# A change to a kernel

A Trainium2 kernel in raw Bass. Each change is traced through the code before it is run; then its result is given, and at the end why.

## The inputs

From the reference program:

~~~python
kernel_name = 'mk_seq_preln_d1_jaxref_r8_b95a69'
~~~

The reference program's inputs, by name, type and shape:

~~~text
L0_attn_x: float32 [4, 512, 128]
L0_attn_ln_g: float32 [128]
L0_attn_ln_b: float32 [128]
L0_attn_W_in: float32 [128, 512]
L0_attn_conv_w: float32 [256, 4]
L0_attn_conv_b: float32 [256]
L0_attn_W_xp: float32 [256, 40]
L0_attn_W_dt: float32 [8, 256]
L0_attn_b_dt: float32 [256]
L0_attn_A_log: float32 [256, 16]
L0_attn_D_param: float32 [256]
L0_attn_W_out: float32 [256, 128]
L0_attn_res_scale: float32 [1]
L0_ffn_t_emb: float32 [4, 128]
L0_ffn_sw1: float32 [128, 256]
L0_ffn_sb1: float32 [256]
L0_ffn_sw3: float32 [128, 256]
L0_ffn_sb3: float32 [256]
L0_ffn_sw2: float32 [256, 128]
L0_ffn_sb2: float32 [128]
L0_ffn_w1: float32 [8, 128, 128]
L0_ffn_b1: float32 [8, 128]
L0_ffn_w2: float32 [8, 128, 128]
L0_ffn_b2: float32 [8, 128]
~~~

## The kernel

This version passes the check below. Parts that the changes do not touch are left out, as marked.

~~~python
import concourse.bass as bass
from concourse import mybir
from contextlib import ExitStack
SEQS, T, D = 4, 512, 128
E, N, R, TAPS = 256, 16, 8, 4
HALF = 2
CH = T // 128
EXPERTS, CLASS = 8, T // 8
HID = 256
VECS = 2 + 5 * HALF + EXPERTS
VECS1 = 2 + 2 * HALF
EPS = 1e-5
KEEP = T + TAPS - 1
STATES = 2
RING = 4
WARM = 16
DECAYS, DRIVES, HCS, CS, BANKS = 8, 4, 3, 2, 4
LEAD = 2
AHEAD = 6
ROW_C, ROW_B, ROW_DT, ROWS, SPLIT = (0, 32, 64), 16, 96, 104, 96
FIRST = {
    "PE": [("warm", 0), ("cols", 0), ("tr1", 0), ("u0a", 0), ("u0b", 0), ("u1a", 0), ("u1b", 0), ("z0", 0), ("z1", 0),
           ("xd", 0), ("tr1_1", 0), ("dt", 0), ("tr1_2", 0), ("tr1_3", 0)],
    "ACT": [("cols", 0), ("xn", 0), ("tr1", 0), ("u0", 0), ("u1", 0), ("z0", 0), ("z1", 0), ("log_exp", 0), ("xd", 0),
            ("soft", 0)],
    "DVE": [("ln1", 0), ("weights", 0), ("cols", 0), ("ln1", 1), ("ln1", 2), ("ln1", 3), ("csel", 0), ("xres", 0),
            ("xn", 1), ("xn", 2), ("xn", 3), ("tr1_1", 0), ("mid", 0), ("tr1_2", 0), ("tr1_3", 0), ("soft", 0)],
    "POOL": [("fac1", 0), ("csel", 0), ("fac1", 1), ("rest", 0), ("low", 0)],
    "SP": [("b_out", 0)],
}
EARLY = {
    "PE": {8: ["cols2"], 9: ["bias"]},
    "DVE": {1: ["xres1"], 2: ["xres2"], 3: ["xres3"], 10: ["cols2"], 11: ["bias"]},
    "ACT": {}, "POOL": {}, "SP": {},
}
PROJ = {
    "PE": {0: ["u0a"], 1: ["u0b"], 2: ["u1a"], 3: ["u1b"], 5: ["z0", "z1"], 6: ["xd"], 7: ["dt"]},
    "ACT": {4: ["u0", "u1"], 6: ["z0", "z1"], 7: ["xd"], 8: ["relu", "exp"], 9: ["ln", "mid"]},
    "DVE": {9: ["cor"]},
    "POOL": {8: ["rest"], 10: ["sum"], 11: ["dt"], 12: ["wdt"], 13: ["low"]},
    "SP": {7: ["b_out"]},
}
FFN = {
    "PE": {0: ["y"], 4: ["wo"], 8: ["tr2"], 10: ["s0", "s1"], 11: ["g0", "g1"], 12: ["eu0", "eu1"], 13: ["fo0"],
# ... lines 45 to 47 left out
    "POOL": {1: ["gate"], 7: ["fac2"], 9: ["x1b"]},
    "SP": {21: ["store"]},
}
LOW_AFTER = next(n for n, steps in PROJ["POOL"].items() if "low" in steps)
OPENS = {"cols": ["cols"], "cols2": ["cols2"], "bias": ["bias"], "tr1": ["tr1"], "u0a": ["u0"], "u1a": ["u1"], "z0": ["z0"], "z1": ["z1"],
         "xd": ["xd"], "dt": ["dt0", "dt1"], "wo": ["wo"], "tr2": ["tr2"], "s0": ["s0"], "s1": ["s1"], "g0": ["g0"],
         "g1": ["g1"], "eu0": ["eu0"], "eu1": ["eu1"], "fo0": ["fo"], "bt": ["bt"]}
def order(engine):
    yield from FIRST[engine]
    for b in range(SEQS):
        for n in range(N):
            yield ("unit", b, n)
            if b == 0:
                yield from ((s, 0) for s in EARLY[engine].get(n, []))
            if b > 1:
                yield from ((s, b - 2) for s in FFN[engine].get(n + N, []))
            if b > 0:
                yield from ((s, b - 1) for s in FFN[engine].get(n, []))
            if b < SEQS - 1:
                yield from ((s, b + 1) for s in PROJ[engine].get(n, []))
    for n in range(2 * N):
        yield from ((s, SEQS - 2) for s in FFN[engine].get(n + N, []))
        yield from ((s, SEQS - 1) for s in FFN[engine].get(n, []))
def bank_uses():
    names = [(name, item[1]) for item in order("PE") if item[0] in OPENS for name in OPENS[item[0]]]
    return {name: u for u, name in enumerate(names)}
def experts_of(j):
    return [(11 * j + 7919 * k) % EXPERTS for k in range(2)]
def classes_of(e):
    return [next(j for j in range(8) if experts_of(j)[k] == e) for k in range(2)]
def build(nc, x, ln_g, ln_b, W_in, conv_w, conv_b, W_xp, W_dt, b_dt, A_log, D_param, W_out, res_scale,
          sw1, sb1, sw3, sb3, sw2, sb2, w1, b1, w2, b2, route, out):
    f32, bf16 = mybir.dt.float32, mybir.dt.bfloat16
    ALU, ACT = mybir.AluOpType, mybir.ActivationFunctionType
    USES = bank_uses()
    b_scratch = nc.dram_tensor("b_scratch", (SEQS, N, T), f32, kind="Internal").ap()
    with ExitStack() as ctx:
        def sb(name, shape, dt=f32):
            return ctx.enter_context(nc.sbuf_tensor(name, shape, dt))
        def ps(name, shape):
            return ctx.enter_context(nc.psum_tensor(name, shape, f32))
        def sem(name):
            return ctx.enter_context(nc.semaphore(name))
        ident = sb("ident", [128, 128])
        sel = sb("sel", [SPLIT, N])
        csel = sb("csel", [SPLIT, N, 128], bf16)
        vec_rows, vec_rows2 = sb("vec_rows", [VECS1, 128]), sb("vec_rows2", [VECS - VECS1, 128])
        cols = sb("cols", [128, VECS])
        g_col, b_col = cols[:, 0:1], cols[:, 1:2]
# ... lines 97 to 100 left out
        xp_in = sb("xp_in", [128, HALF, R + 2 * N])
        w_xp = sb("w_xp", [128, HALF, ROWS])
# ... lines 103 to 115 left out
        xnT = sb("xnT", [128, SEQS, KEEP])
        u2, gz = sb("u2", [128, 2, HALF, T]), sb("gz", [128, 2, HALF, T])
        small = sb("small", [ROWS, 2, T])
        cparts = sb("cparts", [SPLIT, 2, T], bf16)
        crest = sb("crest", [SPLIT, T])
        cmid = sb("cmid", [SPLIT, T], bf16)
        bexp, brelu, bln, bcor = (sb(n, [128, HALF, T]) for n in ("bexp", "brelu", "bln", "bcor"))
        dt, wdt = sb("dt", [128, 2, HALF, T]), sb("wdt", [128, 2, HALF, T])
        bbc = sb("bbc", [128, RING * STATES, T])
        decay = sb("decay", [128, DECAYS, T])
        drive = sb("drive", [128, DRIVES, HALF, T])
        h = sb("h", [128, 2, HALF, T])
        hc = sb("hc", [128, HCS, HALF, T])
        xn = hc[:, 0:2].rearrange("p r h t -> p (r h t)").rearrange("p (b c d) -> p b c d", b=SEQS, c=CH)
        yd, yg = sb("yd", [128, HALF, T]), sb("yg", [128, HALF, T])
        taps = yd[:, :, :].rearrange("p h t -> p (h t)").rearrange("p (e k) -> p e k", k=TAPS)
        w_e2 = yg[:, :, :].rearrange("p h t -> p (h t)").rearrange("p (e c) -> p e c", e=EXPERTS)
        x1, x1b = sb("x1", [128, CH, D]), sb("x1b", [128, CH, D])
        xn2, xT = sb("xn2", [128, CH, D]), sb("xT", [128, T])
        hs1, hs = sb("hs1", [128, HALF, T]), sb("hs", [128, HALF, T])
        he = sb("he", [128, EXPERTS, 2 * CLASS])
        fo = hs1[:, 0]
        res = sb("res", [128, 2, CH, D])
        cbc = [ps(f"cbc{i}", [128, T]) for i in range(CS)]
        yacc = ps("yacc", [128, HALF, T])
        bank = [ps(f"bank{i}", [128, T]) for i in range(BANKS)]
        early = [yacc[:, 0, :], yacc[:, 1, :], cbc[0][:, :]]
        x_in = [sem(f"x_in{b}") for b in range(SEQS)]
        in_vecs, in_vecs2, in_w_in, in_w_mid, in_w_scan, in_w_ffn = (
            sem(n) for n in ("in_vecs", "in_vecs2", "in_w_in", "in_w_mid", "in_w_scan", "in_w_ffn"))
        const_ok, pad_ok, conv_ok, xpz_ok, xpw_ok = (sem(n) for n in ("const_ok", "pad_ok", "conv_ok", "xpz_ok", "xpw_ok"))
        a_ok, aneg_ok, e2h_ok, bias_ok, cols_ok = (sem(n) for n in ("a_ok", "aneg_ok", "e2h_ok", "bias_ok", "cols_ok"))
        cols2_ok, sel_ok, early_ok = (sem(n) for n in ("cols2_ok", "sel_ok", "early_ok"))
        stat1_ok, mv1_ok, fac1_ok, facr_ok, stat2_ok, mv2_ok, fac2_ok = (
            sem(n) for n in ("stat1_ok", "mv1_ok", "fac1_ok", "facr_ok", "stat2_ok", "mv2_ok", "fac2_ok"))
        pool_chain = sem("pool_chain")
        xn_ok, xres_ok, xnT_ok, u2_ok, gz_ok = (sem(n) for n in ("xn_ok", "xres_ok", "xnT_ok", "u2_ok", "gz_ok"))
        small_ok, hi_ok, rest_ok, mid_ok, low_ok = (sem(n) for n in ("small_ok", "hi_ok", "rest_ok", "mid_ok", "low_ok"))
        b_out = sem("b_out")
        bbc_in = [sem(f"bbc_in{i}") for i in range(RING)]
        babs_ok, brelu_ok, bexp_ok, bln_ok = (sem(n) for n in ("babs_ok", "brelu_ok", "bexp_ok", "bln_ok"))
        bcor_ok, bcor2_ok, bsum_ok, dt_ok, wdt_ok = (sem(n) for n in ("bcor_ok", "bcor2_ok", "bsum_ok", "dt_ok", "wdt_ok"))
        filled = sem("filled")
        freed = [sem(f"freed{i}") for i in range(BANKS)]
        decay_ok, drive_ok, scan_ok, hc_ok, cbc_ok, yacc_ok = (
            sem(n) for n in ("decay_ok", "drive_ok", "scan_ok", "hc_ok", "cbc_ok", "yacc_ok"))
        yd_ok, yg_ok, x1_ok, x1b_ok, xn2_ok, xT_ok = (sem(n) for n in ("yd_ok", "yg_ok", "x1_ok", "x1b_ok", "xn2_ok", "xT_ok"))
        hs1_ok, hs_ok, he_ok, fo_ok, res_ok = (sem(n) for n in ("hs1_ok", "hs_ok", "he_ok", "fo_ok", "res_ok"))
        stored = sem("stored")
        def tokens(v):
            return v.rearrange("(i c jj) d -> jj i c d", c=CH, jj=2)
        def softplus_end(eng, on, s, b, hfs=slice(0, HALF)):
            halves, done = hfs.stop - hfs.start, 2 * b + hfs.stop
            if s == "sum":
                eng.wait_ge(bcor2_ok, done)
                eng.wait_ge(brelu_ok, done)
                on.tensor_tensor(out=brelu[:, hfs, :], in0=brelu[:, hfs, :], in1=bcor[:, hfs, :],
                                 op=ALU.add).then_inc(bsum_ok, halves)
            elif s == "dt":
                eng.wait_ge(bln_ok, done)
                eng.wait_ge(bsum_ok, done)
                on.tensor_tensor(out=dt[:, b % 2, hfs], in0=bln[:, hfs, :], in1=brelu[:, hfs, :],
                                 op=ALU.add).then_inc(dt_ok, halves)
            else:
                eng.wait_ge(dt_ok, done)
                if b == 0:
                    eng.wait_ge(u2_ok, 2)
                on.tensor_tensor(out=wdt[:, b % 2, hfs], in0=dt[:, b % 2, hfs], in1=u2[:, b % 2, hfs],
                                 op=ALU.mult).then_inc(wdt_ok, halves)
        def second_part(eng, copy, b):
            eng.wait_ge(rest_ok, b + 1)
            copy(cparts[32:64, b % 2], crest[32:64, :]).then_inc(mid_ok, 1)
            copy(cmid[64:96, :], crest[64:96, :]).then_inc(mid_ok, 1)
        def gate(eng, on, b):
            eng.wait_ge(yd_ok, 2 * (b + 1))
            if b == 0:
                eng.wait_ge(e2h_ok, 1)
            if b >= 1:
                eng.wait_ge(x1_ok, b)
            on.tensor_tensor(out=yg[:, :, :], in0=yd[:, :, :], in1=gz[:, b % 2], op=ALU.mult).then_inc(yg_ok, 1)
        def drives(g):
            return g + 2
        block = ctx.enter_context(nc.Block())
        @block.sync
        def _(sp):
# ... lines 201 to 213 left out
            sp.dma_start(w_out[:, :, :], W_out.rearrange("(h p) d -> p h d", p=128)).then_inc(in_w_ffn, 16)
            sp.dma_start(w_s1[:, :], sw1).then_inc(in_w_ffn, 16)
            sp.dma_start(w_s3[:, :], sw3).then_inc(in_w_ffn, 16)
            sp.dma_start(w_s2[:, :, :], sw2.rearrange("(h p) d -> p h d", p=128)).then_inc(in_w_ffn, 16)
            sp.dma_start(w_e1[:, :, :], w1.rearrange("e c h -> c e h")).then_inc(in_w_ffn, 16)
            sp.dma_start(w_e2, w2.rearrange("e h c -> h e c")).then_inc(in_w_ffn, 16)
            sp.dma_start(rs_col[:, :], res_scale.partition_broadcast(128)).then_inc(in_w_ffn, 16)
            def load_b(g):
                b, n = divmod(g, N)
                if g >= RING * STATES:
                    sp.wait_ge(drive_ok, drives(g + STATES - RING * STATES - 1))
                at = g % (RING * STATES)
                sp.dma_start(bbc[:, at:at + STATES, :].rearrange("p n t -> p (n t)"),
                             b_scratch[b, n:n + STATES, :].rearrange("n t -> (n t)").partition_broadcast(128))\
                  .then_inc(bbc_in[g // STATES % RING], 16)
            for item in order("SP"):
                if item[0] == "unit":
                    g = N * item[1] + item[2] + AHEAD
                    if g % STATES == 0 and g < N * SEQS:
                        load_b(g)
                if item[0] == "b_out":
                    b = item[1]
                    sp.wait_ge(small_ok, b + 1)
                    sp.dma_start(b_scratch[b], small[ROW_B:ROW_B + N, b % 2, :]).then_inc(b_out, 16)
                    sp.wait_ge(b_out, 16 * (b + 1))
                    if b == 0:
                        for g in range(0, AHEAD, STATES):
                            load_b(g)
                if item[0] == "store":
                    b = item[1]
                    sp.wait_ge(res_ok, b + 1)
                    for jj in range(2):
                        sp.dma_start(tokens(out[b])[jj], res[64 * jj:64 * jj + 64, b % 2]).then_inc(stored, 16)
            sp.wait_ge(stored, 32 * SEQS)
        @block.gpsimd
        def _(pool):
            chain, tt = [0], nc.gpsimd.tensor_tensor
            def link(ins):
                chain[0] += 1
                ins.then_inc(pool_chain, 1)
                pool.wait_ge(pool_chain, chain[0])
# ... lines 255 to 265 left out
            def factors(mv, seqs, k):
                f = [tiny[:, k + i, seqs, :] for i in range(8)]
                link(tt(out=f[0], in0=mv[:, seqs, :, 1], in1=k_eps[:, seqs, :], op=ALU.add))
                link(tt(out=f[1], in0=f[0], in1=k_mhalf[:, seqs, :], op=ALU.pow))
                link(tt(out=f[2], in0=mv[:, seqs, :, 0], in1=k_mone[:, seqs, :], op=ALU.mult))
                return f
            def unit(g):
                b, n = divmod(g, N)
                if n == 0:
                    pool.wait_ge(wdt_ok, 2 * (b + 1))
                if g % STATES == 0:
                    pool.wait_ge(bbc_in[g // STATES % RING], 16 * (g // STATES // RING + 1))
                if g >= DRIVES:
                    pool.wait_ge(scan_ok, 2 * (g - DRIVES + 1))
                nc.gpsimd.tensor_tensor(out=drive[:, g % DRIVES], in0=wdt[:, b % 2],
                                        in1=bbc[:, g % (RING * STATES), :].unsqueeze(1).broadcast_to([128, HALF, T]),
                                        op=ALU.mult).then_inc(drive_ok, 1)
            for item in order("POOL"):
                s, b = item[0], item[1]
                if s == "unit":
                    g = N * b + item[2]
                    if g == 0:
                        pool.wait_ge(bbc_in[0], 16)
                        for hf in range(HALF):
                            pool.wait_ge(wdt_ok, hf + 1)
                            nc.gpsimd.tensor_tensor(out=drive[:, 0, hf], in0=wdt[:, 0, hf], in1=bbc[:, 0, :],
                                                    op=ALU.mult).then_inc(drive_ok, 1)
                        for ahead in range(1, LEAD):
                            unit(ahead)
                    if g + LEAD < N * SEQS:
                        unit(g + LEAD)
                elif s == "csel":
                    link(nc.gpsimd.memset(sel[:, :], 0.0))
                    for q in ROW_C:
                        ins = nc.gpsimd.affine_select(out=sel[:, :], in_=sel[:, :], compare_op=ALU.not_equal,
                                                      fill=1.0, base=-q, pattern=[[-1, N]], channel_multiplier=1)
                        if q == ROW_C[-1]:
                            ins.then_inc(sel_ok, 1)
                        else:
                            link(ins)
                elif s == "fac1":
                    seqs = slice(0, 1) if b == 0 else slice(1, SEQS)
                    pool.wait_ge(mv1_ok, CH if b == 0 else CH * SEQS)
                    f = factors(mv1, seqs, 0)
                    link(tt(out=f[3], in0=f[1], in1=f[1], op=ALU.mult))
# ... lines 311 to 313 left out
                    link(tt(out=f[7], in0=f[6], in1=f[1], op=ALU.mult))
                    tt(out=tiny[:, 12, seqs, :], in0=f[7], in1=f[2], op=ALU.mult).then_inc(fac1_ok, 1)
                    tt(out=tiny[:, 13, seqs, :], in0=f[1], in1=k_one[:, seqs, :], op=ALU.add)
                    tt(out=tiny[:, 14, seqs, :], in0=f[1], in1=f[2], op=ALU.mult).then_inc(facr_ok, 1)
                elif s == "rest":
                    pool.wait_ge(hi_ok, b + 1)
                    tt(out=crest[:, :], in0=small[0:SPLIT, b % 2], in1=cparts[:, b % 2],
                       op=ALU.subtract).then_inc(rest_ok, 1)
                elif s == "low":
                    pool.wait_ge(rest_ok, b + 1)
                    if b > 0:
                        pool.wait_ge(drive_ok, drives(N * (b - 1) + LOW_AFTER + LEAD))
                    pool.wait_ge(mid_ok, 2 * (b + 1))
                    tt(out=cparts[64:96, b % 2], in0=crest[64:96, :], in1=cmid[64:96, :],
                       op=ALU.subtract).then_inc(low_ok, 1)
                    pool.wait_ge(low_ok, b + 1)
                elif s in ("sum", "dt", "wdt") and b > 0:
                    softplus_end(pool, nc.gpsimd, s, b)
                elif s == "gate" and b < SEQS - 1:
                    gate(pool, nc.gpsimd, b)
                elif s == "fac2":
                    pool.wait_ge(mv2_ok, CH * (b + 1))
                    f = factors(mv2, slice(b, b + 1), 8)
                    tt(out=f[3], in0=f[1], in1=f[2], op=ALU.mult).then_inc(fac2_ok, 1)
# ... lines 338 to 344 left out
        def _(act):
# ... lines 346 to 350 left out
            def full(step, b):
                u = USES[step, b]
                act.wait_ge(filled, u + 1)
                return bank[u % BANKS], u % BANKS
            def log_exp():
                nc.scalar.preload_act_table_set("natural_log_exp_and_others")
            def decays(g):
                b, n = divmod(g, N)
                for hf in range(HALF):
                    if n == 0:
                        act.wait_ge(dt_ok, 2 * b + hf + 1)
                    r = 2 * g + hf
                    if r >= DECAYS:
                        act.wait_ge(scan_ok, r - DECAYS + 1)
                    fn(decay[:, r % DECAYS, :], dt[:, b % 2, hf, :], ACT.Exp,
                       scale=a_neg[:, hf, n:n + 1]).then_inc(decay_ok, 1)
            for item in order("ACT"):
                s, b = item[0], item[1]
# ... lines 369 to 414 left out
                elif s == "xd":
                    m, k = full(s, b)
                    fn(small[:, b % 2], m[0:ROWS, :], ACT.Identity).then_inc(small_ok, 1)
                    act.wait_ge(small_ok, b + 1)
                    act.sem_inc(freed[k], 1)
                    fn(cparts[:, b % 2], small[0:SPLIT, b % 2], ACT.Identity).then_inc(hi_ok, 1)
                elif s == "mid":
                    second_part(act, nc.scalar.copy, b)
                elif s in ("soft", "relu", "exp", "ln"):
                    for hfs in ([slice(0, 1), slice(1, 2)] if b == 0 else [slice(0, HALF)]):
                        halves, done = hfs.stop - hfs.start, 2 * b + hfs.stop
# ... lines 426 to 474 left out
        def _(pe):
            mm = nc.tensor.matmul
            def take(step, b):
                u = USES[step, b]
                if u >= BANKS:
                    pe.wait_ge(freed[u % BANKS], u // BANKS)
                return bank[u % BANKS]
            def accumulate(g):
                b, n = divmod(g, N)
                pe.wait_ge(hc_ok, g + 1)
                if n == 0 and b >= 1:
                    pe.wait_ge(yd_ok, 2 * b)
                for hf in range(HALF):
                    ins = mm(yacc[:, hf, :], ident[:, :], hc[:, g % HCS, hf], start=(n == 0), stop=(n == N - 1))
                ins.then_inc(yacc_ok, 1)
            def broadcast(g):
                b, n = divmod(g, N)
                if n == 0:
                    pe.wait_ge(low_ok, b + 1)
                    pe.wait_ge(mid_ok, 2 * (b + 1))
                if g >= CS:
                    pe.wait_ge(hc_ok, g - CS + 1)
                mm(cbc[g % CS][:, :], csel[:, n, :], cparts[:, b % 2], start=True, stop=True).then_inc(cbc_ok, 1)
            for item in order("PE"):
                s, b = item[0], item[1]
                if s == "unit":
                    n = item[2]
                    g = N * b + n
                    if g == 0:
                        pe.wait_ge(const_ok, 2)
                        pe.wait_ge(xnT_ok, SEQS)
                        broadcast(0)
                    if g + 1 < N * SEQS:
                        broadcast(g + 1)
                    if n >= 1:
                        accumulate(g - 1)
                elif s == "warm":
                    pe.wait_ge(const_ok, 1)
                    for i in range(WARM):
                        mm(cbc[1][:, 0:128], ident[:, :], ident[:, :], start=True, stop=True)
                elif s == "cols":
                    pe.wait_ge(in_vecs, 16 * 4)
                    nc.tensor.transpose(take(s, b)[:, 0:VECS1], vec_rows[:, :], ident[0:VECS1, 0:VECS1]).then_inc(filled, 1)
                elif s == "cols2":
                    pe.wait_ge(in_vecs2, 16 * 4)
                    rows = VECS - VECS1
                    nc.tensor.transpose(take(s, b)[:, 0:rows], vec_rows2[:, :], ident[0:rows, 0:rows]).then_inc(filled, 1)
# ... lines 522 to 554 left out
                elif s in ("z0", "z1"):
                    m = take(s, b)
                    hf = int(s[1])
                    mm(m[:, :], w_in[:, E + hf * 128:E + (hf + 1) * 128], xnT[:, b, TAPS - 1:],
                       start=True, stop=True).then_inc(filled, 1)
                elif s == "xd":
                    m = take(s, b)
                    if b == 0:
                        pe.wait_ge(xpw_ok, 9 + 1)
                    pe.wait_ge(u2_ok, 2 * (b + 1))
                    for hf in range(HALF):
                        ins = mm(m[0:ROWS, :], w_xp[:, hf, :], u2[:, b % 2, hf], start=(hf == 0), stop=(hf == 1))
                    ins.then_inc(filled, 1)
                elif s == "dt":
                    pe.wait_ge(small_ok, b + 1)
                    for hf in range(HALF):
                        m = take(f"dt{hf}", b)
# ... lines 572 to 626 left out
        def _(dve):
            v = nc.vector
            def full(step, b):
                u = USES[step, b]
                dve.wait_ge(filled, u + 1)
                return bank[u % BANKS], u % BANKS
            def stats(src, stat, mv, stat_ok, mv_ok, b):
                for c in range(CH):
                    v.bn_stats(out=stat[:, b, c, :], in_=src[:, c, :]).then_inc(stat_ok, 1)
                for c in range(CH):
                    dve.wait_ge(stat_ok, CH * b + c + 1)
                    v.bn_aggr(out=mv[:, b, c, :], in_=stat[:, b, c, :]).then_inc(mv_ok, 1)
            def correction(b, hfs=slice(0, HALF)):
                halves, done = hfs.stop - hfs.start, 2 * b + hfs.stop
                dve.wait_ge(bexp_ok, done)
                v.tensor_scalar(bcor[:, hfs, :], bexp[:, hfs, :], 1.0, 1.0, ALU.add, ALU.subtract).then_inc(bcor_ok, halves)
                dve.wait_ge(bcor_ok, done)
                v.tensor_tensor(out=bcor[:, hfs, :], in0=bexp[:, hfs, :], in1=bcor[:, hfs, :],
                                op=ALU.subtract).then_inc(bcor2_ok, halves)
            v.memset(w_xp[:, :, :], 0.0).then_inc(xpz_ok, 1)
            for item in order("DVE"):
                s, b = item[0], item[1]
                if s == "unit":
                    n = item[2]
                    g = N * b + n
                    if g > 0:
                        dve.wait_ge(drive_ok, drives(g))
                    for hf in range(HALF):
                        r = 2 * g + hf
                        dve.wait_ge(decay_ok, r + 1)
                        if g == 0:
                            dve.wait_ge(drive_ok, hf + 1)
                        v.tensor_tensor_scan(h[:, g % 2, hf, :], decay[:, r % DECAYS, :], drive[:, g % DRIVES, hf], 0.0,
                                             ALU.mult, ALU.add).then_inc(scan_ok, 1)
                    dve.wait_ge(scan_ok, 2 * g + 2)
                    dve.wait_ge(cbc_ok, g + 1)
                    if g == 0:
                        dve.wait_ge(early_ok, SEQS - 1)
                    if g >= HCS:
                        dve.wait_ge(yacc_ok, g - HCS + 1)
                    v.tensor_tensor(out=hc[:, g % HCS], in0=h[:, g % 2],
                                    in1=cbc[g % CS][:, :].unsqueeze(1).broadcast_to([128, HALF, T]),
                                    op=ALU.mult).then_inc(hc_ok, 1)
                elif s == "ln1":
                    dve.wait_ge(x_in[b], 32)
                    stats(xin[:, b], stat1, mv1, stat1_ok, mv1_ok, b)
                elif s == "weights":
                    dve.wait_ge(in_w_in, 32)
                    for k in range(TAPS):
                        ins = v.tensor_tensor(out=w_conv[:, k, :], in0=w_in[:, 0:E], in1=taps[:, :, k], op=ALU.mult)
                    ins.then_inc(conv_ok, 1)
                    dve.wait_ge(in_w_mid, 32)
                    dve.wait_ge(xpz_ok, 1)
                    for hf in range(HALF):
                        for q in ROW_C:
                            v.tensor_copy(w_xp[:, hf, q:q + N], xp_in[:, hf, R + N:R + 2 * N]).then_inc(xpw_ok, 1)
                        v.tensor_copy(w_xp[:, hf, ROW_B:ROW_B + N], xp_in[:, hf, R:R + N]).then_inc(xpw_ok, 1)
                        v.tensor_copy(w_xp[:, hf, ROW_DT:ROWS], xp_in[:, hf, 0:R]).then_inc(xpw_ok, 1)
                    dve.wait_ge(a_ok, 1)
                    v.tensor_scalar(a_neg[:, :, :], a_exp[:, :, :], -1.0, None, ALU.mult).then_inc(aneg_ok, 1)
                elif s == "cols":
                    m, k = full(s, b)
                    v.tensor_copy(cols[:, 0:VECS1], m[:, 0:VECS1]).then_inc(cols_ok, 1)
                    dve.wait_ge(cols_ok, 1)
                    dve.sem_inc(freed[k], 1)
                elif s == "cols2":
                    m, k = full(s, b)
                    v.tensor_copy(cols[:, VECS1:VECS], m[:, 0:VECS - VECS1]).then_inc(cols2_ok, 1)
                    dve.wait_ge(cols2_ok, 1)
                    dve.sem_inc(freed[k], 1)
                elif s == "csel":
                    dve.wait_ge(sel_ok, 1)
                    v.tensor_copy(csel[:, :, :], sel[:, :].unsqueeze(2).broadcast_to([SPLIT, N, 128])).then_inc(const_ok, 1)
                elif s == "xn":
                    dve.wait_ge(fac1_ok, 2)
                    for c in range(CH):
# ... lines 703 to 705 left out
                elif s in ("tr1_1", "tr1_2", "tr1_3"):
                    q = int(s[4:])
                    dve.wait_ge(early_ok, q)
                    v.tensor_scalar(xnT[:, q, TAPS - 1:].rearrange("p (i j) -> p j i", j=8),
                                    early[q - 1].rearrange("p (j i) -> p j i", j=8), g_col, b_col,
                                    ALU.mult, ALU.add).then_inc(xnT_ok, 1)
                elif s == "mid":
                    second_part(dve, v.tensor_copy, b)
                elif s in ("xres", "xres1", "xres2", "xres3"):
                    q = int(s[4:] or 0)
                    dve.wait_ge(facr_ok, min(q, 1) + 1)
# ... lines 717 to 784 left out
_INS = ['L0_attn_x', 'L0_attn_ln_g', 'L0_attn_ln_b', 'L0_attn_W_in', 'L0_attn_conv_w', 'L0_attn_conv_b',
# ... lines 786 to 788 left out
def kernel(**inputs):
# ... lines 790 to 795 left out
    for name in _INS:
        a = _np.ascontiguousarray(inputs[name])
        arrays[f"in_{name}_dram"] = a
        args.append(nc.dram_tensor(f"in_{name}_dram", a.shape, _mybir.dt.from_np(a.dtype), kind="ExternalInput").ap())
    route = _np.zeros((EXPERTS + 1, CH, 128), _np.float32)
    for j in range(8):
        at = slice(64 * (j % 2), 64 * (j % 2) + 64)
# ... lines 803 to 806 left out
    args.append(nc.dram_tensor("route_dram", route.shape, _mybir.dt.float32, kind="ExternalInput").ap())
    args.append(nc.dram_tensor("out_0_dram", (SEQS, T, D), _mybir.dt.float32, kind="ExternalOutput").ap())
# ... lines 809 to 812 left out
~~~

## The check

Each version is built for the chip and then run in the instruction-level simulator with its race detector on. The run must end, and the outputs must be finite and agree with the reference within bounds. A version can fail by a data race, a semaphore race, a deadlock, NaN or inf, wrong values, a read of memory that it has not written, or a refusal by the build. The simulator fills memory that was never written with NaN and refuses most reads of bytes that still belong to an earlier tile.

## Change 1, to the kernel above

~~~diff
--- before.py
+++ after.py
@@ -14,19 +14,19 @@
 STATES = 2
 RING = 4
 WARM = 16
-DECAYS, DRIVES, HCS, CS, BANKS = 8, 4, 3, 2, 4
+DECAYS, DRIVES, HCS, BANKS = 8, 4, 3, 4
 LEAD = 2
 AHEAD = 6
-ROW_C, ROW_B, ROW_DT, ROWS, SPLIT = (0, 32, 64), 16, 96, 104, 96
+ROW_DT, ROWS = 2 * N, 2 * N + R
 FIRST = {
     "PE": [("warm", 0), ("cols", 0), ("tr1", 0), ("u0a", 0), ("u0b", 0), ("u1a", 0), ("u1b", 0), ("z0", 0), ("z1", 0),
            ("xd", 0), ("tr1_1", 0), ("dt", 0), ("tr1_2", 0), ("tr1_3", 0)],
     "ACT": [("cols", 0), ("xn", 0), ("tr1", 0), ("u0", 0), ("u1", 0), ("z0", 0), ("z1", 0), ("log_exp", 0), ("xd", 0),
             ("soft", 0)],
-    "DVE": [("ln1", 0), ("weights", 0), ("cols", 0), ("ln1", 1), ("ln1", 2), ("ln1", 3), ("csel", 0), ("xres", 0),
-            ("xn", 1), ("xn", 2), ("xn", 3), ("tr1_1", 0), ("mid", 0), ("tr1_2", 0), ("tr1_3", 0), ("soft", 0)],
-    "POOL": [("fac1", 0), ("csel", 0), ("fac1", 1), ("rest", 0), ("low", 0)],
-    "SP": [("b_out", 0)],
+    "DVE": [("ln1", 0), ("weights", 0), ("cols", 0), ("ln1", 1), ("ln1", 2), ("ln1", 3), ("xres", 0),
+            ("xn", 1), ("xn", 2), ("xn", 3), ("tr1_1", 0), ("tr1_2", 0), ("tr1_3", 0), ("soft", 0)],
+    "POOL": [("fac1", 0), ("fac1", 1)],
+    "SP": [("bc_out", 0)],
 }
 EARLY = {
     "PE": {8: ["cols2"], 9: ["bias"]},
@@ -35,10 +35,10 @@
 }
 PROJ = {
     "PE": {0: ["u0a"], 1: ["u0b"], 2: ["u1a"], 3: ["u1b"], 5: ["z0", "z1"], 6: ["xd"], 7: ["dt"]},
-    "ACT": {4: ["u0", "u1"], 6: ["z0", "z1"], 7: ["xd"], 8: ["relu", "exp"], 9: ["ln", "mid"]},
+    "ACT": {4: ["u0", "u1"], 6: ["z0", "z1"], 7: ["xd"], 8: ["relu", "exp"], 9: ["ln"]},
     "DVE": {9: ["cor"]},
-    "POOL": {8: ["rest"], 10: ["sum"], 11: ["dt"], 12: ["wdt"], 13: ["low"]},
-    "SP": {7: ["b_out"]},
+    "POOL": {10: ["sum"], 11: ["dt"], 12: ["wdt"]},
+    "SP": {7: ["bc_out"]},
 }
 FFN = {
     "PE": {0: ["y"], 4: ["wo"], 8: ["tr2"], 10: ["s0", "s1"], 11: ["g0", "g1"], 12: ["eu0", "eu1"], 13: ["fo0"],
@@ -48,7 +48,6 @@
     "POOL": {1: ["gate"], 7: ["fac2"], 9: ["x1b"]},
     "SP": {21: ["store"]},
 }
-LOW_AFTER = next(n for n, steps in PROJ["POOL"].items() if "low" in steps)
 OPENS = {"cols": ["cols"], "cols2": ["cols2"], "bias": ["bias"], "tr1": ["tr1"], "u0a": ["u0"], "u1a": ["u1"], "z0": ["z0"], "z1": ["z1"],
          "xd": ["xd"], "dt": ["dt0", "dt1"], "wo": ["wo"], "tr2": ["tr2"], "s0": ["s0"], "s1": ["s1"], "g0": ["g0"],
          "g1": ["g1"], "eu0": ["eu0"], "eu1": ["eu1"], "fo0": ["fo"], "bt": ["bt"]}
@@ -80,7 +79,7 @@
     f32, bf16 = mybir.dt.float32, mybir.dt.bfloat16
     ALU, ACT = mybir.AluOpType, mybir.ActivationFunctionType
     USES = bank_uses()
-    b_scratch = nc.dram_tensor("b_scratch", (SEQS, N, T), f32, kind="Internal").ap()
+    bc_scratch = nc.dram_tensor("bc_scratch", (SEQS, N, 2, T), f32, kind="Internal").ap()
     with ExitStack() as ctx:
         def sb(name, shape, dt=f32):
             return ctx.enter_context(nc.sbuf_tensor(name, shape, dt))
@@ -89,8 +88,6 @@
         def sem(name):
             return ctx.enter_context(nc.semaphore(name))
         ident = sb("ident", [128, 128])
-        sel = sb("sel", [SPLIT, N])
-        csel = sb("csel", [SPLIT, N, 128], bf16)
         vec_rows, vec_rows2 = sb("vec_rows", [VECS1, 128]), sb("vec_rows2", [VECS - VECS1, 128])
         cols = sb("cols", [128, VECS])
         g_col, b_col = cols[:, 0:1], cols[:, 1:2]
@@ -116,13 +113,10 @@
         xnT = sb("xnT", [128, SEQS, KEEP])
         u2, gz = sb("u2", [128, 2, HALF, T]), sb("gz", [128, 2, HALF, T])
         small = sb("small", [ROWS, 2, T])
-        cparts = sb("cparts", [SPLIT, 2, T], bf16)
-        crest = sb("crest", [SPLIT, T])
-        cmid = sb("cmid", [SPLIT, T], bf16)
         bexp, brelu, bln, bcor = (sb(n, [128, HALF, T]) for n in ("bexp", "brelu", "bln", "bcor"))
         dt, wdt = sb("dt", [128, 2, HALF, T]), sb("wdt", [128, 2, HALF, T])
-        bbc = sb("bbc", [128, RING * STATES, T])
-        decay = sb("decay", [128, DECAYS, T])
+        bcbc = sb("bcbc", [128, RING * STATES, 2, T])
+        decay_sb = sb("decay_sb", [128, DECAYS - 2, T])
         drive = sb("drive", [128, DRIVES, HALF, T])
         h = sb("h", [128, 2, HALF, T])
         hc = sb("hc", [128, HCS, HALF, T])
@@ -132,33 +126,33 @@
         w_e2 = yg[:, :, :].rearrange("p h t -> p (h t)").rearrange("p (e c) -> p e c", e=EXPERTS)
         x1, x1b = sb("x1", [128, CH, D]), sb("x1b", [128, CH, D])
         xn2, xT = sb("xn2", [128, CH, D]), sb("xT", [128, T])
-        hs1, hs = sb("hs1", [128, HALF, T]), sb("hs", [128, HALF, T])
+        hs1, hs = sb("hs1", [128, HALF, T]), yd
         he = sb("he", [128, EXPERTS, 2 * CLASS])
         fo = hs1[:, 0]
         res = sb("res", [128, 2, CH, D])
-        cbc = [ps(f"cbc{i}", [128, T]) for i in range(CS)]
+        decay_ps = [ps(f"decay{i}", [128, T]) for i in range(2)]
+        decay = [decay_sb[:, i, :] for i in range(DECAYS - 2)] + [bk[:, :] for bk in decay_ps]
         yacc = ps("yacc", [128, HALF, T])
         bank = [ps(f"bank{i}", [128, T]) for i in range(BANKS)]
-        early = [yacc[:, 0, :], yacc[:, 1, :], cbc[0][:, :]]
+        early = [yacc[:, 0, :], yacc[:, 1, :], decay_ps[1][:, :]]
         x_in = [sem(f"x_in{b}") for b in range(SEQS)]
         in_vecs, in_vecs2, in_w_in, in_w_mid, in_w_scan, in_w_ffn = (
             sem(n) for n in ("in_vecs", "in_vecs2", "in_w_in", "in_w_mid", "in_w_scan", "in_w_ffn"))
-        const_ok, pad_ok, conv_ok, xpz_ok, xpw_ok = (sem(n) for n in ("const_ok", "pad_ok", "conv_ok", "xpz_ok", "xpw_ok"))
+        const_ok, pad_ok, conv_ok, xpw_ok = (sem(n) for n in ("const_ok", "pad_ok", "conv_ok", "xpw_ok"))
         a_ok, aneg_ok, e2h_ok, bias_ok, cols_ok = (sem(n) for n in ("a_ok", "aneg_ok", "e2h_ok", "bias_ok", "cols_ok"))
-        cols2_ok, sel_ok, early_ok = (sem(n) for n in ("cols2_ok", "sel_ok", "early_ok"))
+        cols2_ok, early_ok, warm_ok = (sem(n) for n in ("cols2_ok", "early_ok", "warm_ok"))
         stat1_ok, mv1_ok, fac1_ok, facr_ok, stat2_ok, mv2_ok, fac2_ok = (
             sem(n) for n in ("stat1_ok", "mv1_ok", "fac1_ok", "facr_ok", "stat2_ok", "mv2_ok", "fac2_ok"))
         pool_chain = sem("pool_chain")
         xn_ok, xres_ok, xnT_ok, u2_ok, gz_ok = (sem(n) for n in ("xn_ok", "xres_ok", "xnT_ok", "u2_ok", "gz_ok"))
-        small_ok, hi_ok, rest_ok, mid_ok, low_ok = (sem(n) for n in ("small_ok", "hi_ok", "rest_ok", "mid_ok", "low_ok"))
-        b_out = sem("b_out")
-        bbc_in = [sem(f"bbc_in{i}") for i in range(RING)]
+        small_ok, bc_out = sem("small_ok"), sem("bc_out")
+        bcbc_in = [sem(f"bcbc_in{i}") for i in range(RING)]
         babs_ok, brelu_ok, bexp_ok, bln_ok = (sem(n) for n in ("babs_ok", "brelu_ok", "bexp_ok", "bln_ok"))
         bcor_ok, bcor2_ok, bsum_ok, dt_ok, wdt_ok = (sem(n) for n in ("bcor_ok", "bcor2_ok", "bsum_ok", "dt_ok", "wdt_ok"))
         filled = sem("filled")
         freed = [sem(f"freed{i}") for i in range(BANKS)]
-        decay_ok, drive_ok, scan_ok, hc_ok, cbc_ok, yacc_ok = (
-            sem(n) for n in ("decay_ok", "drive_ok", "scan_ok", "hc_ok", "cbc_ok", "yacc_ok"))
+        decay_ok, drive_ok, scan_ok, hc_ok, yacc_ok = (
+            sem(n) for n in ("decay_ok", "drive_ok", "scan_ok", "hc_ok", "yacc_ok"))
         yd_ok, yg_ok, x1_ok, x1b_ok, xn2_ok, xT_ok = (sem(n) for n in ("yd_ok", "yg_ok", "x1_ok", "x1b_ok", "xn2_ok", "xT_ok"))
         hs1_ok, hs_ok, he_ok, fo_ok, res_ok = (sem(n) for n in ("hs1_ok", "hs_ok", "he_ok", "fo_ok", "res_ok"))
         stored = sem("stored")
@@ -182,10 +176,6 @@
                     eng.wait_ge(u2_ok, 2)
                 on.tensor_tensor(out=wdt[:, b % 2, hfs], in0=dt[:, b % 2, hfs], in1=u2[:, b % 2, hfs],
                                  op=ALU.mult).then_inc(wdt_ok, halves)
-        def second_part(eng, copy, b):
-            eng.wait_ge(rest_ok, b + 1)
-            copy(cparts[32:64, b % 2], crest[32:64, :]).then_inc(mid_ok, 1)
-            copy(cmid[64:96, :], crest[64:96, :]).then_inc(mid_ok, 1)
         def gate(eng, on, b):
             eng.wait_ge(yd_ok, 2 * (b + 1))
             if b == 0:
@@ -218,27 +208,28 @@
             sp.dma_start(w_e1[:, :, :], w1.rearrange("e c h -> c e h")).then_inc(in_w_ffn, 16)
             sp.dma_start(w_e2, w2.rearrange("e h c -> h e c")).then_inc(in_w_ffn, 16)
             sp.dma_start(rs_col[:, :], res_scale.partition_broadcast(128)).then_inc(in_w_ffn, 16)
-            def load_b(g):
+            def load_bc(g):
                 b, n = divmod(g, N)
                 if g >= RING * STATES:
                     sp.wait_ge(drive_ok, drives(g + STATES - RING * STATES - 1))
+                    sp.wait_ge(hc_ok, g + STATES - RING * STATES)
                 at = g % (RING * STATES)
-                sp.dma_start(bbc[:, at:at + STATES, :].rearrange("p n t -> p (n t)"),
-                             b_scratch[b, n:n + STATES, :].rearrange("n t -> (n t)").partition_broadcast(128))\
-                  .then_inc(bbc_in[g // STATES % RING], 16)
+                sp.dma_start(bcbc[:, at:at + STATES].rearrange("p n k t -> p (n k t)"),
+                             bc_scratch[b, n:n + STATES].rearrange("n k t -> (n k t)").partition_broadcast(128))\
+                  .then_inc(bcbc_in[g // STATES % RING], 16)
             for item in order("SP"):
                 if item[0] == "unit":
                     g = N * item[1] + item[2] + AHEAD
                     if g % STATES == 0 and g < N * SEQS:
-                        load_b(g)
-                if item[0] == "b_out":
+                        load_bc(g)
+                if item[0] == "bc_out":
                     b = item[1]
                     sp.wait_ge(small_ok, b + 1)
-                    sp.dma_start(b_scratch[b], small[ROW_B:ROW_B + N, b % 2, :]).then_inc(b_out, 16)
-                    sp.wait_ge(b_out, 16 * (b + 1))
+                    sp.dma_start(bc_scratch[b].rearrange("n k t -> (n k) t"), small[0:ROW_DT, b % 2, :]).then_inc(bc_out, 16)
+                    sp.wait_ge(bc_out, 16 * (b + 1))
                     if b == 0:
                         for g in range(0, AHEAD, STATES):
-                            load_b(g)
+                            load_bc(g)
                 if item[0] == "store":
                     b = item[1]
                     sp.wait_ge(res_ok, b + 1)
@@ -274,35 +265,26 @@
                 if n == 0:
                     pool.wait_ge(wdt_ok, 2 * (b + 1))
                 if g % STATES == 0:
-                    pool.wait_ge(bbc_in[g // STATES % RING], 16 * (g // STATES // RING + 1))
+                    pool.wait_ge(bcbc_in[g // STATES % RING], 16 * (g // STATES // RING + 1))
                 if g >= DRIVES:
                     pool.wait_ge(scan_ok, 2 * (g - DRIVES + 1))
                 nc.gpsimd.tensor_tensor(out=drive[:, g % DRIVES], in0=wdt[:, b % 2],
-                                        in1=bbc[:, g % (RING * STATES), :].unsqueeze(1).broadcast_to([128, HALF, T]),
+                                        in1=bcbc[:, g % (RING * STATES), 0, :].unsqueeze(1).broadcast_to([128, HALF, T]),
                                         op=ALU.mult).then_inc(drive_ok, 1)
             for item in order("POOL"):
                 s, b = item[0], item[1]
                 if s == "unit":
                     g = N * b + item[2]
                     if g == 0:
-                        pool.wait_ge(bbc_in[0], 16)
+                        pool.wait_ge(bcbc_in[0], 16)
                         for hf in range(HALF):
                             pool.wait_ge(wdt_ok, hf + 1)
-                            nc.gpsimd.tensor_tensor(out=drive[:, 0, hf], in0=wdt[:, 0, hf], in1=bbc[:, 0, :],
+                            nc.gpsimd.tensor_tensor(out=drive[:, 0, hf], in0=wdt[:, 0, hf], in1=bcbc[:, 0, 0, :],
                                                     op=ALU.mult).then_inc(drive_ok, 1)
                         for ahead in range(1, LEAD):
                             unit(ahead)
                     if g + LEAD < N * SEQS:
                         unit(g + LEAD)
-                elif s == "csel":
-                    link(nc.gpsimd.memset(sel[:, :], 0.0))
-                    for q in ROW_C:
-                        ins = nc.gpsimd.affine_select(out=sel[:, :], in_=sel[:, :], compare_op=ALU.not_equal,
-                                                      fill=1.0, base=-q, pattern=[[-1, N]], channel_multiplier=1)
-                        if q == ROW_C[-1]:
-                            ins.then_inc(sel_ok, 1)
-                        else:
-                            link(ins)
                 elif s == "fac1":
                     seqs = slice(0, 1) if b == 0 else slice(1, SEQS)
                     pool.wait_ge(mv1_ok, CH if b == 0 else CH * SEQS)
@@ -315,18 +297,6 @@
                     tt(out=tiny[:, 12, seqs, :], in0=f[7], in1=f[2], op=ALU.mult).then_inc(fac1_ok, 1)
                     tt(out=tiny[:, 13, seqs, :], in0=f[1], in1=k_one[:, seqs, :], op=ALU.add)
                     tt(out=tiny[:, 14, seqs, :], in0=f[1], in1=f[2], op=ALU.mult).then_inc(facr_ok, 1)
-                elif s == "rest":
-                    pool.wait_ge(hi_ok, b + 1)
-                    tt(out=crest[:, :], in0=small[0:SPLIT, b % 2], in1=cparts[:, b % 2],
-                       op=ALU.subtract).then_inc(rest_ok, 1)
-                elif s == "low":
-                    pool.wait_ge(rest_ok, b + 1)
-                    if b > 0:
-                        pool.wait_ge(drive_ok, drives(N * (b - 1) + LOW_AFTER + LEAD))
-                    pool.wait_ge(mid_ok, 2 * (b + 1))
-                    tt(out=cparts[64:96, b % 2], in0=crest[64:96, :], in1=cmid[64:96, :],
-                       op=ALU.subtract).then_inc(low_ok, 1)
-                    pool.wait_ge(low_ok, b + 1)
                 elif s in ("sum", "dt", "wdt") and b > 0:
                     softplus_end(pool, nc.gpsimd, s, b)
                 elif s == "gate" and b < SEQS - 1:
@@ -357,12 +327,16 @@
             def decays(g):
                 b, n = divmod(g, N)
                 for hf in range(HALF):
+                    r = 2 * g + hf
                     if n == 0:
                         act.wait_ge(dt_ok, 2 * b + hf + 1)
-                    r = 2 * g + hf
+                    if r == DECAYS - 2:
+                        act.wait_ge(warm_ok, 1)
+                    if r == DECAYS - 1:
+                        act.wait_ge(xnT_ok, SEQS)
                     if r >= DECAYS:
                         act.wait_ge(scan_ok, r - DECAYS + 1)
-                    fn(decay[:, r % DECAYS, :], dt[:, b % 2, hf, :], ACT.Exp,
+                    fn(decay[r % DECAYS], dt[:, b % 2, hf, :], ACT.Exp,
                        scale=a_neg[:, hf, n:n + 1]).then_inc(decay_ok, 1)
             for item in order("ACT"):
                 s, b = item[0], item[1]
@@ -417,9 +391,6 @@
                     fn(small[:, b % 2], m[0:ROWS, :], ACT.Identity).then_inc(small_ok, 1)
                     act.wait_ge(small_ok, b + 1)
                     act.sem_inc(freed[k], 1)
-                    fn(cparts[:, b % 2], small[0:SPLIT, b % 2], ACT.Identity).then_inc(hi_ok, 1)
-                elif s == "mid":
-                    second_part(act, nc.scalar.copy, b)
                 elif s in ("soft", "relu", "exp", "ln"):
                     for hfs in ([slice(0, 1), slice(1, 2)] if b == 0 else [slice(0, HALF)]):
                         halves, done = hfs.stop - hfs.start, 2 * b + hfs.stop
@@ -487,31 +458,20 @@
                 for hf in range(HALF):
                     ins = mm(yacc[:, hf, :], ident[:, :], hc[:, g % HCS, hf], start=(n == 0), stop=(n == N - 1))
                 ins.then_inc(yacc_ok, 1)
-            def broadcast(g):
-                b, n = divmod(g, N)
-                if n == 0:
-                    pe.wait_ge(low_ok, b + 1)
-                    pe.wait_ge(mid_ok, 2 * (b + 1))
-                if g >= CS:
-                    pe.wait_ge(hc_ok, g - CS + 1)
-                mm(cbc[g % CS][:, :], csel[:, n, :], cparts[:, b % 2], start=True, stop=True).then_inc(cbc_ok, 1)
             for item in order("PE"):
                 s, b = item[0], item[1]
                 if s == "unit":
                     n = item[2]
                     g = N * b + n
                     if g == 0:
-                        pe.wait_ge(const_ok, 2)
                         pe.wait_ge(xnT_ok, SEQS)
-                        broadcast(0)
-                    if g + 1 < N * SEQS:
-                        broadcast(g + 1)
                     if n >= 1:
                         accumulate(g - 1)
                 elif s == "warm":
                     pe.wait_ge(const_ok, 1)
                     for i in range(WARM):
-                        mm(cbc[1][:, 0:128], ident[:, :], ident[:, :], start=True, stop=True)
+                        ins = mm(decay_ps[0][:, 0:128], ident[:, :], ident[:, :], start=True, stop=True)
+                    ins.then_inc(warm_ok, 1)
                 elif s == "cols":
                     pe.wait_ge(in_vecs, 16 * 4)
                     nc.tensor.transpose(take(s, b)[:, 0:VECS1], vec_rows[:, :], ident[0:VECS1, 0:VECS1]).then_inc(filled, 1)
@@ -560,7 +520,7 @@
                 elif s == "xd":
                     m = take(s, b)
                     if b == 0:
-                        pe.wait_ge(xpw_ok, 9 + 1)
+                        pe.wait_ge(xpw_ok, 3 * HALF)
                     pe.wait_ge(u2_ok, 2 * (b + 1))
                     for hf in range(HALF):
                         ins = mm(m[0:ROWS, :], w_xp[:, hf, :], u2[:, b % 2, hf], start=(hf == 0), stop=(hf == 1))
@@ -643,7 +603,6 @@
                 dve.wait_ge(bcor_ok, done)
                 v.tensor_tensor(out=bcor[:, hfs, :], in0=bexp[:, hfs, :], in1=bcor[:, hfs, :],
                                 op=ALU.subtract).then_inc(bcor2_ok, halves)
-            v.memset(w_xp[:, :, :], 0.0).then_inc(xpz_ok, 1)
             for item in order("DVE"):
                 s, b = item[0], item[1]
                 if s == "unit":
@@ -656,16 +615,17 @@
                         dve.wait_ge(decay_ok, r + 1)
                         if g == 0:
                             dve.wait_ge(drive_ok, hf + 1)
-                        v.tensor_tensor_scan(h[:, g % 2, hf, :], decay[:, r % DECAYS, :], drive[:, g % DRIVES, hf], 0.0,
+                        v.tensor_tensor_scan(h[:, g % 2, hf, :], decay[r % DECAYS], drive[:, g % DRIVES, hf], 0.0,
                                              ALU.mult, ALU.add).then_inc(scan_ok, 1)
                     dve.wait_ge(scan_ok, 2 * g + 2)
-                    dve.wait_ge(cbc_ok, g + 1)
+                    if g % STATES == 0:
+                        dve.wait_ge(bcbc_in[g // STATES % RING], 16 * (g // STATES // RING + 1))
                     if g == 0:
                         dve.wait_ge(early_ok, SEQS - 1)
                     if g >= HCS:
                         dve.wait_ge(yacc_ok, g - HCS + 1)
                     v.tensor_tensor(out=hc[:, g % HCS], in0=h[:, g % 2],
-                                    in1=cbc[g % CS][:, :].unsqueeze(1).broadcast_to([128, HALF, T]),
+                                    in1=bcbc[:, g % (RING * STATES), 1, :].unsqueeze(1).broadcast_to([128, HALF, T]),
                                     op=ALU.mult).then_inc(hc_ok, 1)
                 elif s == "ln1":
                     dve.wait_ge(x_in[b], 32)
@@ -676,11 +636,10 @@
                         ins = v.tensor_tensor(out=w_conv[:, k, :], in0=w_in[:, 0:E], in1=taps[:, :, k], op=ALU.mult)
                     ins.then_inc(conv_ok, 1)
                     dve.wait_ge(in_w_mid, 32)
-                    dve.wait_ge(xpz_ok, 1)
                     for hf in range(HALF):
-                        for q in ROW_C:
-                            v.tensor_copy(w_xp[:, hf, q:q + N], xp_in[:, hf, R + N:R + 2 * N]).then_inc(xpw_ok, 1)
-                        v.tensor_copy(w_xp[:, hf, ROW_B:ROW_B + N], xp_in[:, hf, R:R + N]).then_inc(xpw_ok, 1)
+                        rows = w_xp[:, hf, 0:ROW_DT].rearrange("p (n k) -> p n k", k=2)
+                        v.tensor_copy(rows[:, :, 0], xp_in[:, hf, R:R + N]).then_inc(xpw_ok, 1)
+                        v.tensor_copy(rows[:, :, 1], xp_in[:, hf, R + N:R + 2 * N]).then_inc(xpw_ok, 1)
                         v.tensor_copy(w_xp[:, hf, ROW_DT:ROWS], xp_in[:, hf, 0:R]).then_inc(xpw_ok, 1)
                     dve.wait_ge(a_ok, 1)
                     v.tensor_scalar(a_neg[:, :, :], a_exp[:, :, :], -1.0, None, ALU.mult).then_inc(aneg_ok, 1)
@@ -694,9 +653,6 @@
                     v.tensor_copy(cols[:, VECS1:VECS], m[:, 0:VECS - VECS1]).then_inc(cols2_ok, 1)
                     dve.wait_ge(cols2_ok, 1)
                     dve.sem_inc(freed[k], 1)
-                elif s == "csel":
-                    dve.wait_ge(sel_ok, 1)
-                    v.tensor_copy(csel[:, :, :], sel[:, :].unsqueeze(2).broadcast_to([SPLIT, N, 128])).then_inc(const_ok, 1)
                 elif s == "xn":
                     dve.wait_ge(fac1_ok, 2)
                     for c in range(CH):
@@ -709,8 +665,6 @@
                     v.tensor_scalar(xnT[:, q, TAPS - 1:].rearrange("p (i j) -> p j i", j=8),
                                     early[q - 1].rearrange("p (j i) -> p j i", j=8), g_col, b_col,
                                     ALU.mult, ALU.add).then_inc(xnT_ok, 1)
-                elif s == "mid":
-                    second_part(dve, v.tensor_copy, b)
                 elif s in ("xres", "xres1", "xres2", "xres3"):
                     q = int(s[4:] or 0)
                     dve.wait_ge(facr_ok, min(q, 1) + 1)
~~~

### Trace

1. The hunks, in order.
 - Constants: `CS`, `ROW_C`, `ROW_B` and `SPLIT` go; `ROW_DT` is 32 and `ROWS` is 40.
 - Orders: `csel`, `mid`, `rest` and `low` go, `b_out` becomes `bc_out`, and `LOW_AFTER` goes.
 - DRAM: `bc_scratch` is (4,16,2,512).
 - SBUF: `sel`, `csel`, `cparts`, `crest` and `cmid` go; `bcbc` has 8 slots of 2x512; `decay_sb` has 6 slots; `hs` becomes `yd`.
 - PSUM: two `decay_ps` banks replace `cbc`; `early[2]` is `decay_ps[1]`.
 - Semaphores: `warm_ok` is new, `bcbc_in` and `bc_out` are renamed, and `xpz_ok`, `sel_ok`, `hi_ok`, `rest_ok`, `mid_ok`, `low_ok` and `cbc_ok` go.
 - SP: `load_bc` has an added `hc_ok` wait.
 - Pool: drives read `bcbc[...,0,:]`.
 - ACT: decays add two waits.
 - PE: `broadcast` goes, the last warm matmul increments, and `xpw_ok` is awaited at 6.
 - DVE: no memset of `w_xp`, interleaved copies, and `hc` reads `bcbc[...,1,:]`.

2. Space, per partition. `bcbc` is 8*2*512*4 = 32768 bytes against 16384, so +16384. Removed: decay 4096, `hs` 4096, `csel` 4096, `sel` 64, `cparts` 2048, `crest` 2048, `cmid` 1024, `w_xp` 2*64*4 = 512, together 17984. SBUF use falls. PSUM: 2 decay + 2 `yacc` + 4 `bank` = 8 banks, all of them.

3. Is all of `w_xp` written without the memset? Columns 0..31 viewed as `(n k)` get B at k=0 and C at k=1, 16 each; `w_xp[:, hf, ROW_DT:ROWS]` covers 32..39. That is all 40 columns. Three increments per half give 6, and `pe.wait_ge(xpw_ok, 3 * HALF)` is 6. The old 10 was (3+1+1)*2. Closed.

4. Values. Row 2n of `small` is B_n and 2n+1 is C_n. `bc_scratch[b].rearrange("n k t -> (n k) t")` takes `small[0:32]`, so [n,0] is B and [n,1] is C. The load flattens two states to 2048 elements into `bcbc[:, at:at+2]`. Pool reads index 0 (B) for the drive, DVE index 1 (C) for `hc`. The former three-part split of C is replaced by fp32 C itself, so precision does not fall.

5. The dt product. Its operand rows move from 96 to 32, a legal tile start by the Trainium skill's page "TensorE: Matmul & The Clock Gate" (0/32/64/96). The lines that load and slice the dt weight are left out; printed code gives no literal 96 there.

6. Can a load overwrite a slot still in use? `load_bc(8)` reuses states 0 and 1: `drive_ok >= drives(1)` = 3 is reached by unit 1's drive (unit 0 adds 2), and `hc_ok >= 8+2-8` = 2 means `hc` 0 and 1 are done. Middle, g=30: it replaces 22 and 23; `drive_ok >= 25` is unit 23, and `hc_ok >= 24` is unit 23. Last, g=62: states 54 and 55, waits 57 and 56. Both readers are covered.

7. Can another increment meet a `bcbc_in` wait? Ring slot 0 is awaited at 16 for g=0 and 32 for g=8. The second DMA on it is issued after `hc_ok` 2 and the drive count 3, so both DVE and Pool have passed the first wait. One DMA per semaphore is in flight. Odd g follows the even wait on the same engine.

8. Does the `hc_ok` wait close a cycle? At unit i (even) SP waits for `hc_ok >= i` before loading i+6. `hc` through i-1 needs only loads through i-1, already issued. At unit 0 g=6 has no wait. `bc_out` for the next sequence is at n=7, and its first state loads at n=10; the `small` it needs comes from ACT at n=7, whose decays need scans, whose drives need loads already issued. No cycle.

9. DRAM order. `sp.wait_ge(bc_out, 16 * (b + 1))` stands between the scratch write and its loads. `small` slot reuse by b+2 on ACT follows decays tied by `scan_ok` to drives of sequence b or later, which needed loads issued after that wait.

10. Decay in PSUM. r=6 and r=7 land in separate 2 KiB banks. The scan has one PSUM input and one SBUF input, within the PSUM page's limit, and ACT writes fp32. For r=14 ACT waits `scan_ok >= 7`, meaning scan 6 has read `decay_ps[0]`; r=127 waits 120, the scan 119 (slot 7). No access by both engines to one bank remains unordered.

11. Early users. Warm matmuls fill `decay_ps[0]`; `warm_ok` on the last covers all 16, since matmuls complete in order, and r=6 waits on it. `early[2]` is written by PE and read by DVE `tr1_3`, which adds to `xnT_ok`; r=7 waits for all `SEQS`. DVE reaches `tr1_3` before its first unit and PE issues its transpose in `FIRST`, so the wait in ACT's decays(3) can be met.

12. PE loses `broadcast`. Its `hc_ok` wait for g+1 was g, and `accumulate(g-1)` waits the same g. `xnT_ok` stays at unit 0, guarding `yacc`. `const_ok` 2 came from `csel`, whose only printed waiter goes too. `hc` no longer reads `cbc`, so `cbc_ok` has no duty as data; it did hold DVE to PE through unit g-2's steps. `yacc_ok >= g-2` holds it through g-3's and guards slot g%3. Whether an unprinted write leaned on that extra unit is not visible.

13. Does `hs = yd` clash? Shape and dtype match. Within sequence b, `gate` reads `yd`, then `yg_ok`, `wo`, `x1`, `tr2`, `s`/`g` and only then `hs`: a data chain puts the `hs` write after the gate read. In the other direction, `fo0` reads `hs[:, 0]` at step 13 of the next block and `fo2` reads `hs[:, 1]` at step 15. The next `yd` needs the finished `yacc`, whose last increment PE issues at `y`, after `fo0` and `fo2`; matmuls complete in order. The waits of the `yd` writer are left out, but it cannot take complete sums without that count. `taps` is consumed by `weights` long before.

14. Forecast. No printed line yields a fault. The riskiest new access is the overlay of `hs` on `yd`, closed by the PE order of `fo0` and `fo2` before the final `ins.then_inc(yacc_ok, 1)`; next is DVE's read of `bcbc`, closed by `sp.wait_ge(hc_ok, g + STATES - RING * STATES)`. The residual doubt is in unprinted waits that may have relied on `cbc_ok`. A pass is expected.

Verdict before the run: it passes the check (chance of passing: 80 in 100).

### Result

The version passed the check.

## Why change 1 passed

A near version failed with a data race:

~~~text
PsumBankConflict: PSUM bank conflict (core 0): Activation READ(bank3) and the earlier PE WRITE(bank3) both use PSUM bank 7, partitions 0-31, and nothing orders them: the earlier instruction is PE instruction #47 and engine Activation is only synchronized with PE instructions through #38.
Prior Instruction I-1098 :  PE Matmult out=[dt.float32@bank3_set+384:[[512, 128], [1, 128]]] in=[dt.float32@ident_set:[[128, 128], [1, 128]], dt.float32@hc_set+1920:[[3072, 128], [1, 128]]] start_tensor_calc=True stop_tensor_calc=True is_transpose=True tile_size=(128, 128) tile_position=(0, 0)  update:S[early_ok]++1
[cut]
~~~

From that version to this one:

~~~diff
--- before.py
+++ after.py
@@ -135,5 +135,5 @@
         yacc = ps("yacc", [128, HALF, T])
         bank = [ps(f"bank{i}", [128, T]) for i in range(BANKS)]
-        early = [yacc[:, 0, :], yacc[:, 1, :], bank[3][:, :]]
+        early = [yacc[:, 0, :], yacc[:, 1, :], decay_ps[1][:, :]]
         x_in = [sem(f"x_in{b}") for b in range(SEQS)]
         in_vecs, in_vecs2, in_w_in, in_w_mid, in_w_scan, in_w_ffn = (
@@ -333,4 +333,6 @@
                     if r == DECAYS - 2:
                         act.wait_ge(warm_ok, 1)
+                    if r == DECAYS - 1:
+                        act.wait_ge(xnT_ok, SEQS)
                     if r >= DECAYS:
                         act.wait_ge(scan_ok, r - DECAYS + 1)
~~~

The place most easily broken is the third early transpose target. With `cbc` gone it needs another PSUM bank, and all eight are taken: two `decay_ps`, two in `yacc`, four in `bank`. This version uses `decay_ps[1][:, :]`. That bank's next user is ACT's decay at r = 7, and `if r == DECAYS - 1:` with `act.wait_ge(xnT_ok, SEQS)` makes ACT wait until every `xnT` write is done, DVE's `tr1_3` with its read of `early[2]` included. That read itself waits for `early_ok`, so PE's transposes are finished too.

The near version put `early[2]` in `bank[3][:, :]`, a bank in the rotation that `take` and `freed` govern, while the early transposes signal only `early_ok`. The message names that pair: a PE transpose into `bank3` that updates `early_ok`, and an Activation read of `bank3`, in PSUM bank 7, with Activation synchronized with PE only through #38 while the write is #47. By `bank_uses`, `bank[3]` holds u1 (use 3) and later dt0 (use 7). PE fills dt0 before `tr1_3`, and its `take` first waits until u1 is freed, so the Activation read is likely that of dt0; the message does not name it.

The rule is the PSUM page's: two engines must be kept apart per bank and 32-partition quadrant.

On a chip. No chip run of this version is shown, and a pass in the simulator leaves that open.

The trace in hindsight. The forecast was right. Step 11 decided it: it pairs `early[2]` with the `xnT_ok` wait at r = 7. Step 12 is right about the lost ordering: `broadcast(g)` was issued inside unit g-1, ahead of that unit's other steps, so `cbc_ok` at g+1 did cover PE through unit g-2. The `yacc_ok` count g-2 is reached by `accumulate(g-3)`, issued at the start of unit g-2, so what is covered is PE through unit g-3's steps plus that accumulate; the difference is one unit, as stated. Steps 5, 12 and 13 rested partly on left-out lines. The pass settles, for the simulator, the dt operand at row 32, the lost `cbc_ok` ordering and `hs = yd`.

To carry over. When a PSUM tile's early, one-off use moves to another bank, find that bank's next user on every engine and check that it waits on a semaphore implying the early write and its read are done; a bank in a rotation guarded by `freed` does not count one-off users.
